# A change to a kernel

A Trainium2 kernel in raw Bass. Each change is traced through the code before it is run; then its result is given, and at the end why.

## The inputs

From the reference program:

~~~python
kernel_name = 'mk_dlrm_tower_d1_rec_r8_82cdd1'
~~~

The reference program's inputs, by name, type and shape:

~~~text
r_dense_x: float32 [2048, 128]
ids: int32 [2048, 26]
tbl_0: float32 [1250, 128]
tbl_1: float32 [1250, 128]
tbl_2: float32 [1250, 128]
tbl_3: float32 [12500, 128]
tbl_4: float32 [1250, 128]
tbl_5: float32 [12500, 128]
tbl_6: float32 [1000, 128]
tbl_7: float32 [125000, 128]
tbl_8: float32 [12500, 128]
tbl_9: float32 [12500, 128]
tbl_10: float32 [12500, 128]
tbl_11: float32 [1000, 128]
tbl_12: float32 [1000, 128]
tbl_13: float32 [1250, 128]
tbl_14: float32 [1000, 128]
tbl_15: float32 [1000, 128]
tbl_16: float32 [12500, 128]
tbl_17: float32 [1000, 128]
tbl_18: float32 [12500, 128]
tbl_19: float32 [12500, 128]
tbl_20: float32 [1250, 128]
tbl_21: float32 [1000, 128]
tbl_22: float32 [1250, 128]
tbl_23: float32 [1250, 128]
tbl_24: float32 [1000, 128]
tbl_25: float32 [1000, 128]
W_top1: float32 [479, 512]
b_top1: float32 [512]
W_top2: float32 [512, 256]
b_top2: float32 [256]
W_top3: float32 [256, 1]
~~~

## The kernel

This version passes the check below.

~~~python
from contextlib import ExitStack
import concourse.bass as bass
import numpy as np
from concourse import mybir
B, D, F = 2048, 128, 27
SIZES = [1250, 1250, 1250, 12500, 1250, 12500, 1000, 125000, 12500, 12500, 12500, 1000, 1000,
         1250, 1000, 1000, 12500, 1000, 12500, 12500, 1250, 1000, 1250, 1250, 1000, 1000]
P = 128
NB, TL, Q, G = 8, 2, 4, 32
C = B // NB
ROWS, CH = 125, 8
NT = 8
RESIDENT = [f for f in range(26) if SIZES[f] == ROWS * CH][:NT]
GATHERED = [f for f in range(26) if f not in RESIDENT]
NG = len(GATHERED)
ORDER = RESIDENT + GATHERED + [26]
FP = 32
H1, H2 = 512, 256
PAIRS = F * (F - 1) // 2
ZI, ZD = 9, 13
ZROWS = ZI * ZD
ZC = PAIRS // ZROWS
def pair_rows():
    flat = [28 * i + d for i in range(F - 1) for d in range(1, ZD + 1)]
    flat += [28 * i + 14 for i in range(PAIRS - len(flat))]
    return flat
def w1_order():
    def row(a, b):
        a, b = min(a, b), max(a, b)
        return a * (F - 1) - a * (a - 1) // 2 + b - a - 1
    rows = [row(ORDER[r // F], ORDER[r % F]) for r in pair_rows()]
    return np.array(rows + list(range(PAIRS, PAIRS + D)))
def build(nc, dense, row_ids, col_ids, tables, w1, b1, w2, b2, w3, y):
    fp32, f32r, i32 = mybir.dt.float32, mybir.dt.float32r, mybir.dt.int32
    ALU, ACT = mybir.AluOpType, mybir.ActivationFunctionType
    scratch = nc.dram_tensor("scratch", (F * F, C), fp32, kind="Internal").ap()
    row_ids_v = row_ids.rearrange("(b q t g) f -> b t g q f", b=NB, q=Q, t=TL)
    dense_v = dense.rearrange("(b q t g) d -> b t g q d", b=NB, q=Q, t=TL)
    with ExitStack() as ctx:
        def sb(name, shape, dt=fp32):
            return ctx.enter_context(nc.sbuf_tensor(name, shape, dt))
        def ps(name, shape, dt=fp32):
            return ctx.enter_context(nc.psum_tensor(name, shape, dt))
        def sem(name):
            return ctx.enter_context(nc.semaphore(name))
        ident = sb("ident", [P, P])
        rowid = sb("rowid", [P, CH])
        ids_all = sb("ids_all", [P, NB, TL, NG], i32)
        idx = sb("idx", [P, TL, NG], i32)
        idb = sb("idb", [P, NT, C], i32)
        stage = sb("stage", [P, 2, CH * D])
        tab_hi = sb("tab_hi", [P, NT, CH, D], f32r)
        tab_lo = sb("tab_lo", [P, NT, CH, D], f32r)
        onehot = sb("onehot", [P, CH, C], f32r)
        rows = sb("rows", [P, TL, NG + 1, D])
        et = sb("et", [P, TL, P, FP])
        zc = sb("zc", [P, F, TL * G])
        z = sb("z", [P, ZC, C])
        z_hi, z_lo = (sb(n, [P, ZC, C], f32r) for n in ("z_hi", "z_lo"))
        dense_hi, dense_lo = (sb(n, [P, C], f32r) for n in ("dense_hi", "dense_lo"))
        w1_hi, w1_lo = (sb(n, [P, ZC + 1, H1], f32r) for n in ("w1_hi", "w1_lo"))
        w2_hi, w2_lo = (sb(n, [P, H1 // P, H2], f32r) for n in ("w2_hi", "w2_lo"))
        w2_stage = sb("w2_stage", [P, H1 // P, H2])
        w3s = sb("w3s", [P, H2 // P])
        b1s = sb("b1s", [P, H1 // P])
        b2s = sb("b2s", [P, H2 // P])
        h1 = sb("h1", [P, H1 // P, C])
        h1_hi, h1_lo = (sb(n, [P, H1 // P, C], f32r) for n in ("h1_hi", "h1_lo"))
        h2 = sb("h2", [P, H2 // P, C])
        ys = sb("ys", [1, C])
        ring_t = [ps(f"ring_t{i}", [P, 512]) for i in range(2)]
        ring_m = [ps(f"ring_m{i}", [P, 512]) for i in range(2)]
        ring_g = [ps(f"ring_g{i}", [P, 8, P]) for i in range(2)]
        l1_bank = [ring_g[1][:, 4 * k:4 * k + 4, :].rearrange("p a c -> p (a c)") for k in range(2)]
        l2_bank, l3_bank = ring_m[1][:, :], ring_m[0][0:1, :]
        def feature(t, slot, n=1):
            return et[:, t, :, slot:slot + n].rearrange("d s f -> d f s")
        memset_done = sem("memset_done")
        consts_ready = sem("consts_ready")
        pad_ready = sem("pad_ready")
        ids0_loaded = sem("ids0_loaded")
        ids_loaded = sem("ids_loaded")
        idx_ready = sem("idx_ready")
        idb_loaded = sem("idb_loaded")
        dense_loaded = [sem(f"dense_loaded{t}") for t in range(TL)]
        gathered = [sem(f"gathered{t}") for t in range(TL)]
        table_loaded = [sem(f"table_loaded{i}") for i in range(2)]
        tiles_begun = sem("tiles_begun")
        weights_loaded = sem("weights_loaded")
        hi_ready = sem("hi_ready")
        lo_ready = sem("lo_ready")
        onehot_ready = sem("onehot_ready")
        onehot_used = sem("onehot_used")
        picked_copied = sem("picked_copied")
        t_full, t_free = sem("t_full"), sem("t_free")
        g_full, g_act, g_dve = sem("g_full"), sem("g_act"), sem("g_dve")
        dense_hi_ready, dense_lo_ready = sem("dense_hi_ready"), sem("dense_lo_ready")
        z_hi_ready, z_lo_ready = sem("z_hi_ready"), sem("z_lo_ready")
        h1_hi_ready, h1_lo_ready = sem("h1_hi_ready"), sem("h1_lo_ready")
        w2_loaded = sem("w2_loaded")
        scratch_written = sem("scratch_written")
        z_loaded = sem("z_loaded")
        l1_full, h1_ready = sem("l1_full"), sem("h1_ready")
        l2_full, h2_ready = sem("l2_full"), sem("h2_ready")
        l3_full, y_ready = sem("l3_full"), sem("y_ready")
        y_stored = sem("y_stored")
        PAIR = NT // 2
        TU = (NG + 1 + 3) // 4
        GU = G // 8
        ZDMA = 4
        STEPS = NT
        T_STEP = 2
        L1_STEP = 4
        def transposed(b, t):
            return (b * TL + t + 1) * TU
        def picked_before_mlp_ends(b):
            return NB * PAIR if isinstance(b, int) and b == NB - 1 else (b + 2) * PAIR
        def g_use(b, t, u):
            return b * (TL * GU) + t * GU + u
        def early(n, depth):
            return isinstance(n, int) and n < depth
        def turns0(b, j):
            first = 5 if early(b, 1) else T_STEP
            return range(TU)[2 * (j - first):2 * (j - first) + 2] if j >= first else []
        def turns1(u):
            return range(TU)[2 * (u - 1):2 * (u - 1) + 2] if u >= 1 else []
        block = ctx.enter_context(nc.Block())
        @block.sync
        def _(sp):
            def load_dense(b, t):
                sp.dma_start(rows[:, t, NG, :], dense_v[b, t]).then_inc(dense_loaded[t], 16)
            def load_idb(b):
                sp.dma_start(idb[:, :, :], col_ids[:, bass.ds(b * C, C)].partition_broadcast(P)).then_inc(idb_loaded, 16)
            def load_table(j):
                if j >= 2:
                    sp.wait_ge(hi_ready, j - 1)
                    sp.wait_ge(lo_ready, j - 1)
                src = tables[RESIDENT[j]].rearrange("(p c) d -> p (c d)", c=CH)
                for rows_ in (slice(0, 112), slice(112, ROWS)):
                    sp.dma_start(stage[rows_, j % 2, :], src[rows_]).then_inc(table_loaded[j % 2], 16)
            for t in range(TL):
                sp.dma_start(ids_all[:, 0, t, :], row_ids_v[0, t]).then_inc(ids0_loaded, 16)
            load_table(0)
            load_idb(0)
            for j in range(1, NT):
                load_table(j)
            for t in range(TL):
                load_dense(0, t)
            with sp.Fori(1, NB) as b:
                for t in range(TL):
                    sp.dma_start(ids_all[:, b, t, :], row_ids_v[b, t]).then_inc(ids_loaded, 16)
            for k in range(ZC + 1):
                if k % 2 == 0:
                    sp.wait_ge(hi_ready, NT - 1 + k // 2)
                    sp.wait_ge(lo_ready, NT - 1 + k // 2)
                n = ZROWS if k < ZC else D
                sp.dma_start(stage[0:n, k // 2, (k % 2) * H1:(k % 2 + 1) * H1],
                             w1[k * ZROWS:k * ZROWS + n]).then_inc(table_loaded[k // 2], 16)
            sp.dma_start(w2_stage[:, :, :], w2.rearrange("(k p) n -> p k n", p=P)).then_inc(w2_loaded, 16)
            sp.dma_start(w3s[:, :], w3).then_inc(weights_loaded, 16)
            sp.dma_start(b1s[:, :], b1).then_inc(weights_loaded, 16)
            sp.dma_start(b2s[:, :], b2).then_inc(weights_loaded, 16)
            def store_y(b):
                sp.wait_ge(y_ready, b + 1)
                sp.dma_start(y[bass.ds(b * C, C), :].rearrange("s o -> o s"), ys[:, :]).then_inc(y_stored, 16)
            def exchange(b):
                sp.wait_ge(g_act, (b + 1) * TL * GU)
                sp.wait_ge(g_dve, (b + 1) * TL * GU)
                if not early(b, 1):
                    sp.wait_ge(z_loaded, b * ZDMA * 16)
                for q in range(Q):
                    sp.dma_start(scratch.rearrange("(i j) c -> i j c", j=F)[:, :, q * TL * G:(q + 1) * TL * G],
                                 zc[32 * q:32 * q + F, :, :]).then_inc(scratch_written, 16)
                sp.wait_ge(scratch_written, (b + 1) * Q * 16)
                if not early(b, 1):
                    sp.wait_ge(z_lo_ready, b)
                base = scratch[0:1, :].offset
                for k in range(ZC):
                    n = min(ZI, F - 1 - ZI * k)
                    src = bass.AP(scratch.tensor, base + (28 * ZI * k + 1) * C, [[28 * C, n], [C, ZD], [1, C]])
                    sp.dma_start(z[0:n * ZD, k, :], src).then_inc(z_loaded, 16)
                src = bass.AP(scratch.tensor, base + 14 * C, [[28 * C, ZD], [1, C]])
                sp.dma_start(z[ZROWS - ZD:ZROWS, ZC - 1, :], src).then_inc(z_loaded, 16)
            def next_inputs(b):
                sp.wait_ge(onehot_ready, b * NT * CH)
                load_idb(b)
                for t in range(TL):
                    sp.wait_ge(t_full, transposed(b - 1, t))
                    load_dense(b, t)
            next_inputs(1)
            exchange(0)
            with sp.Fori(1, NB - 1) as b:
                next_inputs(b + 1)
                exchange(b)
                store_y(b - 1)
            exchange(NB - 1)
            store_y(NB - 2)
            store_y(NB - 1)
            sp.wait_ge(y_stored, NB * 16)
        @block.gpsimd
        def _(pool):
            def gather(t, indices):
                for k, f in enumerate(GATHERED):
                    pool.indirect_dma_start(
                        out=rows[:, t, k, :], out_offset=None, in_=tables[f],
                        in_offset=bass.IndirectOffsetOnAxis(ap=indices[:, k:k + 1], axis=0),
                    ).then_inc(gathered[t], 16)
            pool.memset(ident[:, :], 0.0).then_inc(memset_done, 1)
            pool.iota(rowid[:, :], pattern=[[1, CH]], base=0, channel_multiplier=CH,
                      allow_small_or_imprecise_dtypes=True).then_inc(consts_ready, 1)
            pool.wait_ge(memset_done, 1)
            pool.affine_select(out=ident[:, :], in_=ident[:, :], compare_op=ALU.not_equal, fill=1.0,
                               base=0, pattern=[[-1, P]], channel_multiplier=1).then_inc(consts_ready, 1)
            pool.wait_ge(ids0_loaded, TL * 16)
            for t in range(TL):
                gather(t, ids_all[:, 0, t, :])
            pool.wait_ge(ids_loaded, (NB - 1) * TL * 16)
            with pool.Fori(1, NB) as b:
                for t in range(TL):
                    pool.wait_ge(gathered[t], b * NG * 16)
                    pool.wait_ge(t_full, transposed(b - 1, t))
                    pool.tensor_copy(idx[:, t, :], ids_all[:, b, t, :]).then_inc(idx_ready, 1)
                    pool.wait_ge(idx_ready, (b - 1) * TL + t + 1)
                    pool.sem_inc(tiles_begun, 1)
                    gather(t, idx[:, t, :])
        @block.tensor
        def _(pe):
            def pick_rows(b, j):
                if j % 2 == 0 and not early(b * PAIR + j // 2, 2):
                    pe.wait_ge(picked_copied, b * PAIR + j // 2 - 1)
                if j == 0 and not early(b, 2):
                    pe.wait_ge(y_ready, b - 1)
                if early(b, 1):
                    pe.wait_ge(hi_ready, j + 1)
                    pe.wait_ge(lo_ready, j + 1)
                out = ring_m[(j // 2) % 2][:, (j % 2) * C:(j % 2 + 1) * C]
                for c in range(CH):
                    pe.wait_ge(onehot_ready, (b * NT + j) * CH + c + 1)
                    nc.tensor.matmul(out, tab_hi[0:ROWS, j, c, :], onehot[0:ROWS, c, :], start=(c == 0), stop=False)
                    nc.tensor.matmul(out, tab_lo[0:ROWS, j, c, :], onehot[0:ROWS, c, :],
                                     start=False, stop=(c == CH - 1)).then_inc(onehot_used, 1)
            def transpose_rows(b, t, u):
                if u == 0:
                    pe.wait_ge(gathered[t], (b + 1) * NG * 16)
                    pe.wait_ge(dense_loaded[t], (b + 1) * 16)
                n = (b * TL + t) * TU + u
                if not early(n, 2):
                    pe.wait_ge(t_free, n - 1)
                for f in range(4 * u, min(4 * u + 4, NG + 1)):
                    last = nc.tensor.transpose(ring_t[(t * TU + u) % 2][:, (f % 4) * P:(f % 4 + 1) * P],
                                               rows[:, t, f, :], ident[:, :])
                last.then_inc(t_full, 1)
            def products(b, t):
                pe.wait_ge(t_free, transposed(b, t))
                pe.wait_ge(picked_copied, (b + 1) * PAIR)
                for u in range(GU):
                    if t == 0:
                        for v in turns1(u):
                            transpose_rows(b, 1, v)
                    n = g_use(b, t, u)
                    if not early(n, 2):
                        pe.wait_ge(g_act, n - 1)
                        pe.wait_ge(g_dve, n - 1)
                    if t == 0 and not early(b, 1):
                        if u == 1:
                            layer2(b - 1)
                        if u == 2:
                            layer3(b - 1)
                    for k in range(8):
                        four = et[:, t, (8 * u + k) * Q:(8 * u + k + 1) * Q, :]
                        last = nc.tensor.matmul(ring_g[u % 2][:, k, 0:Q * F], four.rearrange("d s f -> d (s f)"),
                                                four[:, :, 0:F], start=True, stop=True)
                    last.then_inc(g_full, 1)
            def times(out, w_hi, w_lo, x_hi, x_lo, start, stop):
                nc.tensor.matmul(out, w_hi, x_lo, start=start, stop=False)
                nc.tensor.matmul(out, w_lo, x_hi, start=False, stop=False)
                return nc.tensor.matmul(out, w_hi, x_hi, start=False, stop=stop)
            def layer1(b, o):
                if o == 0:
                    pe.wait_ge(z_lo_ready, b + 1)
                    pe.wait_ge(dense_lo_ready, (b + 1) * TL)
                    pe.wait_ge(g_act, (b + 1) * TL * GU)
                    pe.wait_ge(g_dve, (b + 1) * TL * GU)
                out, cols = l1_bank[o // 2][:, (o % 2) * C:(o % 2 + 1) * C], slice(o * P, (o + 1) * P)
                for i in range(ZC + 1):
                    n = ZROWS if i < ZC else D
                    x_hi, x_lo = (z_hi[0:n, i, :], z_lo[0:n, i, :]) if i < ZC else (dense_hi[:, :], dense_lo[:, :])
                    last = times(out, w1_hi[0:n, i, cols], w1_lo[0:n, i, cols], x_hi, x_lo, i == 0, i == ZC)
                if o % 2 == 1:
                    last.then_inc(l1_full, 1)
            def layer2(b):
                pe.wait_ge(h1_lo_ready, (b + 1) * 2)
                pe.wait_ge(picked_copied, picked_before_mlp_ends(b))
                for o in range(H2 // P):
                    for i in range(H1 // P):
                        cols = slice(o * P, (o + 1) * P)
                        last = times(l2_bank[:, o * C:(o + 1) * C], w2_hi[:, i, cols], w2_lo[:, i, cols],
                                     h1_hi[:, i, :], h1_lo[:, i, :], i == 0, i == H1 // P - 1)
                last.then_inc(l2_full, 1)
            def layer3(b):
                pe.wait_ge(h2_ready, b + 1)
                for i in range(H2 // P):
                    last = nc.tensor.matmul(l3_bank[:, 0:C], w3s[:, i:i + 1], h2[:, i, :],
                                            start=(i == 0), stop=(i == H2 // P - 1))
                last.then_inc(l3_full, 1)
            pe.wait_ge(pad_ready, 1)
            pe.wait_ge(consts_ready, 2)
            def one_block(b):
                for j in range(STEPS):
                    for u in turns0(b, j):
                        transpose_rows(b, 0, u)
                    pick_rows(b, j)
                    if j >= L1_STEP and not early(b, 1):
                        layer1(b - 1, j - L1_STEP)
                for t in range(TL):
                    products(b, t)
            one_block(0)
            pe.wait_ge(weights_loaded, 3 * 16)
            pe.wait_ge(lo_ready, NT + 3)
            with pe.Fori(1, NB) as b:
                one_block(b)
            for o in range(H1 // P):
                layer1(NB - 1, o)
            layer2(NB - 1)
            layer3(NB - 1)
        @block.scalar
        def _(act):
            def copy_picked(b, jj):
                act.wait_ge(onehot_used, (b * NT + 2 * jj + 2) * CH)
                src = ring_m[jj % 2][:, :].rearrange("d (h q t g) -> d h q t g", h=2, q=Q, t=TL)
                for t in range(TL):
                    out = et[:, t, :, 2 * jj:2 * jj + 2].rearrange("d (g q) f -> d f q g", q=Q)
                    last = nc.scalar.copy(out, src[:, :, :, t, :])
                last.then_inc(picked_copied, 1)
            def copy_transposed(b, t, u):
                act.wait_ge(t_full, (b * TL + t) * TU + u + 1)
                nf = min(4, NG + 1 - 4 * u)
                nc.scalar.copy(feature(t, NT + 4 * u, nf),
                               ring_t[(t * TU + u) % 2][:, 0:nf * P].rearrange("d (f s) -> d f s", f=nf)).then_inc(t_free, 1)
            def copy_products(b, t):
                if t == 0 and not early(b, 1):
                    act.wait_ge(scratch_written, b * Q * 16)
                for u in range(GU):
                    if t == 0:
                        for v in turns1(u):
                            copy_transposed(b, 1, v)
                    if t == 0 and not early(b, 1):
                        if u == 1:
                            relu2(b - 1)
                        if u == 2:
                            copy_y(b - 1)
                    act.wait_ge(g_full, g_use(b, t, u) + 1)
                    for q in (0, 1):
                        last = nc.scalar.copy(
                            zc[32 * q:32 * q + F, :, t * G + 8 * u:t * G + 8 * u + 8].rearrange("i j s -> i s j"),
                            ring_g[u % 2][32 * q:32 * q + F, :, F * q:F * (q + 1)])
                    last.then_inc(g_act, 1)
            def relu1(b, k):
                act.wait_ge(l1_full, b * 2 + k + 1)
                if k == 0 and not early(b, 1):
                    act.wait_ge(h1_lo_ready, b * 2)
                for o in (2 * k, 2 * k + 1):
                    last = nc.scalar.activation(h1[:, o, :], l1_bank[k][:, (o % 2) * C:(o % 2 + 1) * C], ACT.Relu,
                                                bias=b1s[:, o:o + 1])
                last.then_inc(h1_ready, 1)
            def relu2(b):
                act.wait_ge(l2_full, b + 1)
                for o in range(H2 // P):
                    last = nc.scalar.activation(h2[:, o, :], l2_bank[:, o * C:(o + 1) * C], ACT.Relu, bias=b2s[:, o:o + 1])
                last.then_inc(h2_ready, 1)
            def copy_y(b):
                act.wait_ge(l3_full, b + 1)
                if not early(b, 1):
                    act.wait_ge(y_stored, b * 16)
                nc.scalar.copy(ys[0:1, :], l3_bank[:, 0:C]).then_inc(y_ready, 1)
            def step(b, j):
                for u in turns0(b, j):
                    copy_transposed(b, 0, u)
                if j % 2 == 1:
                    copy_picked(b, j // 2)
                if j in (L1_STEP + 1, L1_STEP + 3) and not early(b, 1):
                    relu1(b - 1, (j - L1_STEP) // 2)
            for j in range(NT):
                act.wait_ge(table_loaded[j % 2], 32 * (j // 2 + 1))
                nc.scalar.copy(tab_hi[0:ROWS, j, :, :].rearrange("p c d -> p (c d)"), stage[0:ROWS, j % 2, :]).then_inc(hi_ready, 1)
                if j >= 1:
                    step(0, j - 1)
            step(0, NT - 1)
            for t in range(TL):
                copy_products(0, t)
            for k in range(2):
                act.wait_ge(table_loaded[k], 32 * (NT // 2 + 1))
                for c in (2 * k, 2 * k + 1):
                    n = ZROWS if c < ZC else D
                    last = nc.scalar.copy(w1_hi[0:n, c, :], stage[0:n, k, (c % 2) * H1:(c % 2 + 1) * H1])
                last.then_inc(hi_ready, 1)
            act.wait_ge(w2_loaded, 16)
            nc.scalar.copy(w2_hi[:, :, :], w2_stage[:, :, :]).then_inc(hi_ready, 1)
            act.wait_ge(weights_loaded, 3 * 16)
            with act.Fori(1, NB) as b:
                for j in range(STEPS):
                    step(b, j)
                for t in range(TL):
                    copy_products(b, t)
            for k in range(2):
                relu1(NB - 1, k)
            relu2(NB - 1)
            copy_y(NB - 1)
        @block.vector
        def _(dve):
            def compare(b, j, chunks=range(CH)):
                if j == 0 and chunks[0] == 0:
                    dve.wait_ge(idb_loaded, (b + 1) * 16)
                for c in chunks:
                    n = (b * NT + j) * CH + c
                    if not early(n, CH):
                        dve.wait_ge(onehot_used, n - CH + 1)
                    nc.vector.tensor_scalar(onehot[0:ROWS, c, :], idb[0:ROWS, j, :],
                                            rowid[0:ROWS, c:c + 1], None, ALU.is_equal).then_inc(onehot_ready, 1)
            def split_dense(b, t):
                dve.wait_ge(t_free, transposed(b, t))
                if t == 0 and not early(b, 1):
                    dve.wait_ge(l1_full, b * 2)
                src = et[:, t, :, F - 1].rearrange("d (g q) -> d q g", q=Q)
                hi, lo = (x[:, :].rearrange("d (q t g) -> d q t g", q=Q, t=TL)[:, :, t, :] for x in (dense_hi, dense_lo))
                nc.vector.tensor_copy(hi, src).then_inc(dense_hi_ready, 1)
                dve.wait_ge(dense_hi_ready, b * TL + t + 1)
                nc.vector.tensor_tensor(lo, src, hi.bitcast(fp32), ALU.subtract).then_inc(dense_lo_ready, 1)
            def split_z(b):
                dve.wait_ge(z_loaded, (b + 1) * ZDMA * 16)
                if not early(b, 1):
                    dve.wait_ge(l1_full, b * 2)
                src, hi, lo = (x[0:ZROWS, :, :].rearrange("p k c -> p (k c)") for x in (z, z_hi, z_lo))
                nc.vector.tensor_copy(hi, src).then_inc(z_hi_ready, 1)
                dve.wait_ge(z_hi_ready, b + 1)
                nc.vector.tensor_tensor(lo, src, hi.bitcast(fp32), ALU.subtract).then_inc(z_lo_ready, 1)
            def split_h1(b, k):
                dve.wait_ge(h1_ready, b * 2 + k + 1)
                if k == 0 and not early(b, 1):
                    dve.wait_ge(l2_full, b)
                src, hi, lo = (x[:, 2 * k:2 * k + 2, :].rearrange("p k c -> p (k c)") for x in (h1, h1_hi, h1_lo))
                nc.vector.tensor_copy(hi, src).then_inc(h1_hi_ready, 1)
                dve.wait_ge(h1_hi_ready, b * 2 + k + 1)
                nc.vector.tensor_tensor(lo, src, hi.bitcast(fp32), ALU.subtract).then_inc(h1_lo_ready, 1)
            def copy_products(b, t, ahead=True):
                if t == 0 and not early(b, 1):
                    dve.wait_ge(scratch_written, b * Q * 16)
                for u in range(GU):
                    if t == TL - 1 and ahead:
                        compare(b + 1, 0, range(u * CH // GU, (u + 1) * CH // GU))
                    dve.wait_ge(g_full, g_use(b, t, u) + 1)
                    for q in (2, 3):
                        last = nc.vector.tensor_copy(
                            zc[32 * q:32 * q + F, :, t * G + 8 * u:t * G + 8 * u + 8].rearrange("i j s -> i s j"),
                            ring_g[u % 2][32 * q:32 * q + F, :, F * q:F * (q + 1)])
                    last.then_inc(g_dve, 1)
            nc.vector.memset(et[:, :, :, F:FP], 0.0).then_inc(pad_ready, 1)
            dve.wait_ge(consts_ready, 2)
            for j in range(NT):
                dve.wait_ge(hi_ready, j + 1)
                nc.vector.tensor_tensor(tab_lo[0:ROWS, j, :, :].rearrange("p c d -> p (c d)"), stage[0:ROWS, j % 2, :],
                                        tab_hi[0:ROWS, j, :, :].rearrange("p c d -> p (c d)").bitcast(fp32),
                                        ALU.subtract).then_inc(lo_ready, 1)
                compare(0, j)
            for t in range(TL):
                split_dense(0, t)
                copy_products(0, t)
            for k in range(2):
                dve.wait_ge(hi_ready, NT + k + 1)
                for c in (2 * k, 2 * k + 1):
                    n = ZROWS if c < ZC else D
                    last = nc.vector.tensor_tensor(w1_lo[0:n, c, :], stage[0:n, k, (c % 2) * H1:(c % 2 + 1) * H1],
                                                   w1_hi[0:n, c, :].bitcast(fp32), ALU.subtract)
                last.then_inc(lo_ready, 1)
            dve.wait_ge(hi_ready, NT + 3)
            nc.vector.tensor_tensor(w2_lo[:, :, :], w2_stage[:, :, :], w2_hi[:, :, :].bitcast(fp32),
                                    ALU.subtract).then_inc(lo_ready, 1)
            def rest_of_block(b, ahead):
                for j in range(1, STEPS):
                    compare(b, j)
                    if j == L1_STEP:
                        split_z(b - 1)
                split_h1(b - 1, 0)
                for t in range(TL):
                    split_dense(b, t)
                    if t == 0:
                        split_h1(b - 1, 1)
                    copy_products(b, t, ahead)
            with dve.Fori(1, NB - 1) as b:
                rest_of_block(b, True)
            rest_of_block(NB - 1, False)
            split_z(NB - 1)
            for k in range(2):
                split_h1(NB - 1, k)
def kernel(**inputs):
    import concourse.bacc as _bacc
    from concourse.bass_utils import run_bass_kernel_spmd as _run
    nc = _bacc.Bacc("TRN2", target_bir_lowering=False, num_devices=1)
    arrays, args = {}, {}
    def give(name, a):
        a = np.ascontiguousarray(a)
        arrays[f"in_{name}"] = a
        args[name] = nc.dram_tensor(f"in_{name}", a.shape, mybir.dt.from_np(a.dtype), kind="ExternalInput").ap()
        return args[name]
    tables = [give(f"tbl_{f}", inputs[f"tbl_{f}"]) for f in range(26)]
    dense = give("r_dense_x", inputs["r_dense_x"])
    ids = np.asarray(inputs["ids"])
    row_ids = give("row_ids", ids[:, GATHERED])
    col_ids = give("col_ids", ids[:, RESIDENT].T)
    w1 = give("W_top1", np.asarray(inputs["W_top1"])[w1_order()])
    w2 = give("W_top2", inputs["W_top2"])
    b1, b2, w3 = (give(n, np.asarray(inputs[n]).reshape(-1, P).T) for n in ("b_top1", "b_top2", "W_top3"))
    y = nc.dram_tensor("out_y", (B, 1), mybir.dt.float32, kind="ExternalOutput").ap()
    build(nc, dense, row_ids, col_ids, tables, w1, b1, w2, b2, w3, y)
    r = _run(nc, [arrays], core_ids=[0])
    return r.results[0]["out_y"]
~~~

## The check

Each version is built for the chip and then run in the instruction-level simulator with its race detector on. The run must end, and the outputs must be finite and agree with the reference within bounds. A version can fail by a data race, a semaphore race, a deadlock, NaN or inf, wrong values, a read of memory that it has not written, or a refusal by the build. The simulator fills memory that was never written with NaN and refuses most reads of bytes that still belong to an earlier tile. The race detector takes semaphore waits and drains, with what follows from them, as order. Queue order serves between TensorE's matmuls and transposes, except in the row-tile case below; on another engine it does not order a compute instruction's write after an earlier compute instruction's read, whatever the distance. It also counts as data races, when nothing orders them, two engines on one PSUM bank and 32-partition quadrant, reads included; two matmuls from different row tiles of one tiling mode into one bank and quadrant; and two Pool instructions in which different Q7 cores both read or both write the same 16 partitions, the cores being counted from each operand's start partition. A wait on an engine's compute instruction covers its earlier compute instructions. Most reads of SBUF or PSUM bytes last written under another tensor's name are refused, padding included.

## Change 1, to the kernel above

~~~diff
--- before.py
+++ after.py
@@ -109,8 +109,8 @@
         GU = G // 8
         ZDMA = 4
         STEPS = NT
-        T_STEP = 2
-        L1_STEP = 4
+        T_STEP = 5
+        L1_STEP = 6
         def transposed(b, t):
             return (b * TL + t + 1) * TU
         def picked_before_mlp_ends(b):
@@ -119,18 +119,20 @@
             return b * (TL * GU) + t * GU + u
         def early(n, depth):
             return isinstance(n, int) and n < depth
-        def turns0(b, j):
-            first = 5 if early(b, 1) else T_STEP
-            return range(TU)[2 * (j - first):2 * (j - first) + 2] if j >= first else []
-        def turns1(u):
-            return range(TU)[2 * (u - 1):2 * (u - 1) + 2] if u >= 1 else []
+        def turns0(j):
+            return range(TU)[2 * (j - T_STEP):2 * (j - T_STEP) + 2] if j >= T_STEP else []
+        def turns1(b, t, u):
+            if early(b, 1):
+                return range(TU) if (t, u) == (1, 0) else []
+            return range(TU)[2 * (u - 1):2 * (u - 1) + 2] if t == 0 and u >= 1 else []
         block = ctx.enter_context(nc.Block())
         @block.sync
         def _(sp):
             def load_dense(b, t):
                 sp.dma_start(rows[:, t, NG, :], dense_v[b, t]).then_inc(dense_loaded[t], 16)
             def load_idb(b):
-                sp.dma_start(idb[:, :, :], col_ids[:, bass.ds(b * C, C)].partition_broadcast(P)).then_inc(idb_loaded, 16)
+                for tabs in (slice(0, 1), slice(1, NT)):
+                    sp.dma_start(idb[:, tabs, :], col_ids[tabs, bass.ds(b * C, C)].partition_broadcast(P)).then_inc(idb_loaded, 16)
             def load_table(j):
                 if j >= 2:
                     sp.wait_ge(hi_ready, j - 1)
@@ -142,10 +144,12 @@
                 sp.dma_start(ids_all[:, 0, t, :], row_ids_v[0, t]).then_inc(ids0_loaded, 16)
             load_table(0)
             load_idb(0)
-            for j in range(1, NT):
-                load_table(j)
+            load_table(1)
             for t in range(TL):
                 load_dense(0, t)
+            for j in range(2, NT):
+                load_table(j)
+            sp.dma_start(w2_stage[:, :, :], w2.rearrange("(k p) n -> p k n", p=P)).then_inc(w2_loaded, 16)
             with sp.Fori(1, NB) as b:
                 for t in range(TL):
                     sp.dma_start(ids_all[:, b, t, :], row_ids_v[b, t]).then_inc(ids_loaded, 16)
@@ -156,7 +160,6 @@
                 n = ZROWS if k < ZC else D
                 sp.dma_start(stage[0:n, k // 2, (k % 2) * H1:(k % 2 + 1) * H1],
                              w1[k * ZROWS:k * ZROWS + n]).then_inc(table_loaded[k // 2], 16)
-            sp.dma_start(w2_stage[:, :, :], w2.rearrange("(k p) n -> p k n", p=P)).then_inc(w2_loaded, 16)
             sp.dma_start(w3s[:, :], w3).then_inc(weights_loaded, 16)
             sp.dma_start(b1s[:, :], b1).then_inc(weights_loaded, 16)
             sp.dma_start(b2s[:, :], b2).then_inc(weights_loaded, 16)
@@ -173,7 +176,7 @@
                                  zc[32 * q:32 * q + F, :, :]).then_inc(scratch_written, 16)
                 sp.wait_ge(scratch_written, (b + 1) * Q * 16)
                 if not early(b, 1):
-                    sp.wait_ge(z_lo_ready, b)
+                    sp.wait_ge(z_lo_ready, b * ZC)
                 base = scratch[0:1, :].offset
                 for k in range(ZC):
                     n = min(ZI, F - 1 - ZI * k)
@@ -251,20 +254,22 @@
                                                rows[:, t, f, :], ident[:, :])
                 last.then_inc(t_full, 1)
             def products(b, t):
-                pe.wait_ge(t_free, transposed(b, t))
-                pe.wait_ge(picked_copied, (b + 1) * PAIR)
+                if t == 0:
+                    pe.wait_ge(t_free, transposed(b, 0))
+                    pe.wait_ge(picked_copied, (b + 1) * PAIR)
                 for u in range(GU):
-                    if t == 0:
-                        for v in turns1(u):
-                            transpose_rows(b, 1, v)
+                    for v in turns1(b, t, u):
+                        transpose_rows(b, 1, v)
+                    if t == 1 and u == 0:
+                        pe.wait_ge(t_free, transposed(b, 1))
                     n = g_use(b, t, u)
                     if not early(n, 2):
                         pe.wait_ge(g_act, n - 1)
                         pe.wait_ge(g_dve, n - 1)
                     if t == 0 and not early(b, 1):
-                        if u == 1:
+                        if u == 2:
                             layer2(b - 1)
-                        if u == 2:
+                        if u == 3:
                             layer3(b - 1)
                     for k in range(8):
                         four = et[:, t, (8 * u + k) * Q:(8 * u + k + 1) * Q, :]
@@ -277,15 +282,17 @@
                 return nc.tensor.matmul(out, w_hi, x_hi, start=False, stop=stop)
             def layer1(b, o):
                 if o == 0:
-                    pe.wait_ge(z_lo_ready, b + 1)
+                    pe.wait_ge(lo_ready, NT + 3)
                     pe.wait_ge(dense_lo_ready, (b + 1) * TL)
                     pe.wait_ge(g_act, (b + 1) * TL * GU)
                     pe.wait_ge(g_dve, (b + 1) * TL * GU)
                 out, cols = l1_bank[o // 2][:, (o % 2) * C:(o % 2 + 1) * C], slice(o * P, (o + 1) * P)
-                for i in range(ZC + 1):
+                for i in [ZC, *range(ZC)]:
                     n = ZROWS if i < ZC else D
+                    if o == 0 and i < ZC:
+                        pe.wait_ge(z_lo_ready, b * ZC + i + 1)
                     x_hi, x_lo = (z_hi[0:n, i, :], z_lo[0:n, i, :]) if i < ZC else (dense_hi[:, :], dense_lo[:, :])
-                    last = times(out, w1_hi[0:n, i, cols], w1_lo[0:n, i, cols], x_hi, x_lo, i == 0, i == ZC)
+                    last = times(out, w1_hi[0:n, i, cols], w1_lo[0:n, i, cols], x_hi, x_lo, i == ZC, i == ZC - 1)
                 if o % 2 == 1:
                     last.then_inc(l1_full, 1)
             def layer2(b):
@@ -307,16 +314,16 @@
             pe.wait_ge(consts_ready, 2)
             def one_block(b):
                 for j in range(STEPS):
-                    for u in turns0(b, j):
+                    for u in turns0(j):
                         transpose_rows(b, 0, u)
                     pick_rows(b, j)
                     if j >= L1_STEP and not early(b, 1):
-                        layer1(b - 1, j - L1_STEP)
+                        for o in (0, 1):
+                            layer1(b - 1, 2 * (j - L1_STEP) + o)
                 for t in range(TL):
                     products(b, t)
             one_block(0)
             pe.wait_ge(weights_loaded, 3 * 16)
-            pe.wait_ge(lo_ready, NT + 3)
             with pe.Fori(1, NB) as b:
                 one_block(b)
             for o in range(H1 // P):
@@ -337,17 +344,27 @@
                 nf = min(4, NG + 1 - 4 * u)
                 nc.scalar.copy(feature(t, NT + 4 * u, nf),
                                ring_t[(t * TU + u) % 2][:, 0:nf * P].rearrange("d (f s) -> d f s", f=nf)).then_inc(t_free, 1)
+            def weight_hi(u):
+                if u == 0:
+                    act.wait_ge(w2_loaded, 16)
+                    nc.scalar.copy(w2_hi[:, :, :], w2_stage[:, :, :]).then_inc(hi_ready, 1)
+                elif u <= 2:
+                    k = u - 1
+                    act.wait_ge(table_loaded[k], 32 * (NT // 2 + 1))
+                    for c in (2 * k, 2 * k + 1):
+                        n = ZROWS if c < ZC else D
+                        last = nc.scalar.copy(w1_hi[0:n, c, :], stage[0:n, k, (c % 2) * H1:(c % 2 + 1) * H1])
+                    last.then_inc(hi_ready, 1)
             def copy_products(b, t):
                 if t == 0 and not early(b, 1):
                     act.wait_ge(scratch_written, b * Q * 16)
                 for u in range(GU):
-                    if t == 0:
-                        for v in turns1(u):
-                            copy_transposed(b, 1, v)
+                    for v in turns1(b, t, u):
+                        copy_transposed(b, 1, v)
                     if t == 0 and not early(b, 1):
-                        if u == 1:
+                        if u == 2:
                             relu2(b - 1)
-                        if u == 2:
+                        if u == 3:
                             copy_y(b - 1)
                     act.wait_ge(g_full, g_use(b, t, u) + 1)
                     for q in (0, 1):
@@ -355,6 +372,8 @@
                             zc[32 * q:32 * q + F, :, t * G + 8 * u:t * G + 8 * u + 8].rearrange("i j s -> i s j"),
                             ring_g[u % 2][32 * q:32 * q + F, :, F * q:F * (q + 1)])
                     last.then_inc(g_act, 1)
+                    if early(b, 1) and t == 0:
+                        weight_hi(u)
             def relu1(b, k):
                 act.wait_ge(l1_full, b * 2 + k + 1)
                 if k == 0 and not early(b, 1):
@@ -374,12 +393,14 @@
                     act.wait_ge(y_stored, b * 16)
                 nc.scalar.copy(ys[0:1, :], l3_bank[:, 0:C]).then_inc(y_ready, 1)
             def step(b, j):
-                for u in turns0(b, j):
+                for u in turns0(j):
                     copy_transposed(b, 0, u)
+                if j == L1_STEP + 1 and not early(b, 1):
+                    relu1(b - 1, 0)
                 if j % 2 == 1:
                     copy_picked(b, j // 2)
-                if j in (L1_STEP + 1, L1_STEP + 3) and not early(b, 1):
-                    relu1(b - 1, (j - L1_STEP) // 2)
+                if j == L1_STEP + 1 and not early(b, 1):
+                    relu1(b - 1, 1)
             for j in range(NT):
                 act.wait_ge(table_loaded[j % 2], 32 * (j // 2 + 1))
                 nc.scalar.copy(tab_hi[0:ROWS, j, :, :].rearrange("p c d -> p (c d)"), stage[0:ROWS, j % 2, :]).then_inc(hi_ready, 1)
@@ -388,14 +409,6 @@
             step(0, NT - 1)
             for t in range(TL):
                 copy_products(0, t)
-            for k in range(2):
-                act.wait_ge(table_loaded[k], 32 * (NT // 2 + 1))
-                for c in (2 * k, 2 * k + 1):
-                    n = ZROWS if c < ZC else D
-                    last = nc.scalar.copy(w1_hi[0:n, c, :], stage[0:n, k, (c % 2) * H1:(c % 2 + 1) * H1])
-                last.then_inc(hi_ready, 1)
-            act.wait_ge(w2_loaded, 16)
-            nc.scalar.copy(w2_hi[:, :, :], w2_stage[:, :, :]).then_inc(hi_ready, 1)
             act.wait_ge(weights_loaded, 3 * 16)
             with act.Fori(1, NB) as b:
                 for j in range(STEPS):
@@ -409,8 +422,8 @@
         @block.vector
         def _(dve):
             def compare(b, j, chunks=range(CH)):
-                if j == 0 and chunks[0] == 0:
-                    dve.wait_ge(idb_loaded, (b + 1) * 16)
+                if j <= 1 and chunks[0] == 0:
+                    dve.wait_ge(idb_loaded, (2 * b + 1 + j) * 16)
                 for c in chunks:
                     n = (b * NT + j) * CH + c
                     if not early(n, CH):
@@ -430,10 +443,11 @@
                 dve.wait_ge(z_loaded, (b + 1) * ZDMA * 16)
                 if not early(b, 1):
                     dve.wait_ge(l1_full, b * 2)
-                src, hi, lo = (x[0:ZROWS, :, :].rearrange("p k c -> p (k c)") for x in (z, z_hi, z_lo))
-                nc.vector.tensor_copy(hi, src).then_inc(z_hi_ready, 1)
-                dve.wait_ge(z_hi_ready, b + 1)
-                nc.vector.tensor_tensor(lo, src, hi.bitcast(fp32), ALU.subtract).then_inc(z_lo_ready, 1)
+                for k in range(ZC):
+                    src, hi, lo = (x[0:ZROWS, k, :] for x in (z, z_hi, z_lo))
+                    nc.vector.tensor_copy(hi, src).then_inc(z_hi_ready, 1)
+                    dve.wait_ge(z_hi_ready, b * ZC + k + 1)
+                    nc.vector.tensor_tensor(lo, src, hi.bitcast(fp32), ALU.subtract).then_inc(z_lo_ready, 1)
             def split_h1(b, k):
                 dve.wait_ge(h1_ready, b * 2 + k + 1)
                 if k == 0 and not early(b, 1):
@@ -442,6 +456,19 @@
                 nc.vector.tensor_copy(hi, src).then_inc(h1_hi_ready, 1)
                 dve.wait_ge(h1_hi_ready, b * 2 + k + 1)
                 nc.vector.tensor_tensor(lo, src, hi.bitcast(fp32), ALU.subtract).then_inc(h1_lo_ready, 1)
+            def weight_lo(u):
+                if u <= 2:
+                    dve.wait_ge(hi_ready, NT + u + 1)
+                if u == 0:
+                    nc.vector.tensor_tensor(w2_lo[:, :, :], w2_stage[:, :, :], w2_hi[:, :, :].bitcast(fp32),
+                                            ALU.subtract).then_inc(lo_ready, 1)
+                elif u <= 2:
+                    k = u - 1
+                    for c in (2 * k, 2 * k + 1):
+                        n = ZROWS if c < ZC else D
+                        last = nc.vector.tensor_tensor(w1_lo[0:n, c, :], stage[0:n, k, (c % 2) * H1:(c % 2 + 1) * H1],
+                                                       w1_hi[0:n, c, :].bitcast(fp32), ALU.subtract)
+                    last.then_inc(lo_ready, 1)
             def copy_products(b, t, ahead=True):
                 if t == 0 and not early(b, 1):
                     dve.wait_ge(scratch_written, b * Q * 16)
@@ -454,31 +481,23 @@
                             zc[32 * q:32 * q + F, :, t * G + 8 * u:t * G + 8 * u + 8].rearrange("i j s -> i s j"),
                             ring_g[u % 2][32 * q:32 * q + F, :, F * q:F * (q + 1)])
                     last.then_inc(g_dve, 1)
+                    if early(b, 1) and t == 0:
+                        weight_lo(u)
             nc.vector.memset(et[:, :, :, F:FP], 0.0).then_inc(pad_ready, 1)
             dve.wait_ge(consts_ready, 2)
             for j in range(NT):
+                compare(0, j)
                 dve.wait_ge(hi_ready, j + 1)
                 nc.vector.tensor_tensor(tab_lo[0:ROWS, j, :, :].rearrange("p c d -> p (c d)"), stage[0:ROWS, j % 2, :],
                                         tab_hi[0:ROWS, j, :, :].rearrange("p c d -> p (c d)").bitcast(fp32),
                                         ALU.subtract).then_inc(lo_ready, 1)
-                compare(0, j)
             for t in range(TL):
                 split_dense(0, t)
                 copy_products(0, t)
-            for k in range(2):
-                dve.wait_ge(hi_ready, NT + k + 1)
-                for c in (2 * k, 2 * k + 1):
-                    n = ZROWS if c < ZC else D
-                    last = nc.vector.tensor_tensor(w1_lo[0:n, c, :], stage[0:n, k, (c % 2) * H1:(c % 2 + 1) * H1],
-                                                   w1_hi[0:n, c, :].bitcast(fp32), ALU.subtract)
-                last.then_inc(lo_ready, 1)
-            dve.wait_ge(hi_ready, NT + 3)
-            nc.vector.tensor_tensor(w2_lo[:, :, :], w2_stage[:, :, :], w2_hi[:, :, :].bitcast(fp32),
-                                    ALU.subtract).then_inc(lo_ready, 1)
             def rest_of_block(b, ahead):
                 for j in range(1, STEPS):
                     compare(b, j)
-                    if j == L1_STEP:
+                    if j == L1_STEP - 1:
                         split_z(b - 1)
                 split_h1(b - 1, 0)
                 for t in range(TL):
~~~

### Trace

**1. Hunks in order.**
- `T_STEP` goes 2→5 and `L1_STEP` 4→6: PE and ACT positions of `ring_t` transposes and `l1_bank` work.
- `turns0(j)` and `turns1(b, t, u)`: in block 0, all t=1 transposes move to (t, u) = (1, 0).
- `load_idb`: two DMAs (table 0, tables 1..7) on `idb_loaded`.
- Dense loads and `w2_stage` are issued earlier.
- `exchange`: `z_lo_ready` is counted per chunk, `b * ZC`.
- `products`: `t_free` wait split by t; `layer2`/`layer3` move from u=1/2 to u=2/3.
- `layer1`: `lo_ready` wait moves in, dense chunk goes first, per-chunk `z_lo_ready` waits; two o's per step.
- ACT: `weight_hi` inside block 0's products; `relu2`/`copy_y` at u=2/3; `relu1` 0 and 1 both at step 7, around `copy_picked`.
- DVE: `compare` waits `(2*b+1+j)*16`; `split_z` per chunk; `weight_lo`; `compare(0, j)` before `tab_lo`; `split_z` after step 5.

**2. Constants.** `SIZES` holds nine 1000s and eight are taken, so NG=18 and TU=(18+1+3)//4=5. Also PAIR=4, GU=4, PAIRS=351, ZC=3. `turns0` gives j=5: 0,1; j=6: 2,3; j=7: 4. `turns1` for b≥1 gives u=1: 0,1; u=2: 2,3; u=3: 4. All five units are covered on PE and ACT alike.

**3. `load_idb` and its waits.** Each call issues two DMAs back to back: `idb[:, 0:1, :]`, then `idb[:, 1:8, :]`, both `.then_inc(idb_loaded, 16)`, with no wait between them. For block 0, DVE now executes `dve.wait_ge(idb_loaded, 16)` before `compare(0, 0)` and 32 before `compare(0, 1)`. Can 16 be reached by increments other than the first DMA's? The final value is 32, and both DMAs are in flight. The Trainium skill's page "DMA: Bandwidth & Descriptors" says that a DMA's 16 increments come from up to 16 engines finishing independently, that completion is not FIFO per issuing engine, and that two DMAs in flight sharing one semaphore let a wait for the first pass early. Eight increments from each DMA, or sixteen with some from the second, satisfy the wait while part of `idb[:, 0, :]` is still unwritten. Nothing printed closes this: SP puts no wait between the two. The wait can be met by different increments.

**4. Does another wait rescue it?** Before `compare(0, 0)` DVE has only `consts_ready` ≥ 2, from Pool. `hi_ready` comes after the compare now and concerns tables only. For b=1, `next_inputs(1)` again issues both together, and DVE waits for 48 and then 64, so the situation repeats. The wait for 32 (or 64) is sound, being the full sum. Other shared semaphores were checked for contrast: `table_loaded` is waited for at 32 per pair, `scratch_written` at 64 per block, `z_loaded` at 64, `weights_loaded` at 48 and `ids0_loaded` at 32. All are full sums; only `idb_loaded` is waited for at a partial sum.

**5. Block 0 order.** `compare(0, j)` needs `onehot_used` from pick j-1, which needs `hi_ready` and `lo_ready` ≥ j. `tab_lo` j-1 precedes `compare(0, j)` on DVE, and `hi_ready` j comes before ACT's `step(0, j-1)`. No cycle. At (1, 0), PE transposes, ACT copies the same five before its `g_full` wait, and DVE's `split_dense(0, 1)` waits for `t_free` 10. That count does not depend on DVE's later work.

**6. Weights.** `hi_ready` becomes 9 (w2), 10 and 11 (w1); `weight_lo(u)` waits 9, 10, 11. The w1 loads into `stage` wait for 7 and 8, which are table counts, so the moved w2 increment does not satisfy them falsely. `layer1` waits `lo_ready` 11 before any w1 use, and PE reaches `layer2` after that, so w2_lo is covered too.

**7. `layer1` accumulation.** The order is [3, 0, 1, 2], start at `i == ZC`, stop at `i == ZC - 1`. Each o finishes before the next starts in the same bank, and the first half's finished values only need reading. For o=0 the chunk waits are `b*3 + i + 1`, up to `3(b+1)`; later o's follow on PE. `split_z(b-1)` runs after `compare(b, 5)`, before `compare(b, 6)`, so PE's `layer1` at j=6 gets its operands without a cycle.

**8. `l1_bank` reuse after moving `layer2`.** `l1_bank[1]` is `ring_g[1][:, 4:8, :]`, the second bank of that 4096-byte-per-partition tensor. PE writes it in `layer1` at j=7, ACT reads it in `relu1(b-1, 1)`, and `products(b, 0)` rewrites it at u=1, k=4..7. Which PE wait now covers the read? For b=1, `picked_copied` ≥ 8 is met by `copy_picked(1, 3)`, which ACT executes before `relu1(0, 1)`. At u=1 the transposes need `t_free` 14 and 15; 15 is reached by t=0's last copy, also earlier. For n=9, `g_act` and `g_dve` ≥ 8 are block 0 counts. `gathered` and `dense_loaded` do not depend on `relu1`. The former cover, `layer2`'s `h1_lo_ready` wait ahead of u=1's matmuls, now sits at u=2. So the PE write and the ACT read of this bank are unordered: a second fault, a data race in block 1. `l1_bank[0]` is covered, because `relu1(0, 0)` precedes `copy_picked(1, 3)`.

**9. Remaining places.** `et[:, t, :, 26]` is rewritten at u=4 in the next block. The picks of that block wait for DVE compares issued after both `split_dense` calls, so its readers are done. `h2` and `l2_bank` move together on PE and ACT by one u, and `layer3` still waits `h2_ready`. `exchange` waits `z_lo_ready` 3b, the sum for blocks 0..b-1, so `z` is not overwritten early.

**10. Weighing.** Two faults stand. The partial wait on `idb_loaded` sits before the first compare of block 0, on every run, with both DMAs issued unordered. The `l1_bank[1]` race comes only in block 1. The earlier fault is a wait that increments of two DMAs can meet, so the forecast is a semaphore race on `idb_loaded`, with the PSUM data race as the next candidate.

Verdict before the run: it fails with a semaphore race (chance of passing: 3 in 100).

### Result

The version failed with a semaphore race.

~~~text
SemaphoreRace: DVE (I-1832) waits for semaphore $106 idb_loaded >= 16, which can be met by SP (I-56) (incremented it to 16) and also by SP (I-57) (incremented it to 32): on hardware the wait may pass after either.
~~~

## Trying a fix

Step 3 found it: SP's I-56 and I-57 both raise $106 `idb_loaded` (to 16 and 32) while DVE's I-1832 waits for 16. Here each DMA gets its own semaphore. Step 8's `l1_bank[1]` overwrite needs a `h1_ready` wait on PE; both are mended here.

~~~diff
--- before.py
+++ after.py
@@ -82,5 +82,5 @@
         ids_loaded = sem("ids_loaded")
         idx_ready = sem("idx_ready")
-        idb_loaded = sem("idb_loaded")
+        idb_loaded = [sem(f"idb_loaded{k}") for k in range(2)]
         dense_loaded = [sem(f"dense_loaded{t}") for t in range(TL)]
         gathered = [sem(f"gathered{t}") for t in range(TL)]
@@ -132,6 +132,6 @@
                 sp.dma_start(rows[:, t, NG, :], dense_v[b, t]).then_inc(dense_loaded[t], 16)
             def load_idb(b):
-                for tabs in (slice(0, 1), slice(1, NT)):
-                    sp.dma_start(idb[:, tabs, :], col_ids[tabs, bass.ds(b * C, C)].partition_broadcast(P)).then_inc(idb_loaded, 16)
+                for k, tabs in enumerate((slice(0, 1), slice(1, NT))):
+                    sp.dma_start(idb[:, tabs, :], col_ids[tabs, bass.ds(b * C, C)].partition_broadcast(P)).then_inc(idb_loaded[k], 16)
             def load_table(j):
                 if j >= 2:
@@ -263,4 +263,6 @@
                     if t == 1 and u == 0:
                         pe.wait_ge(t_free, transposed(b, 1))
+                    if t == 0 and u == 1 and not early(b, 1):
+                        pe.wait_ge(h1_ready, b * 2)
                     n = g_use(b, t, u)
                     if not early(n, 2):
@@ -424,5 +426,5 @@
             def compare(b, j, chunks=range(CH)):
                 if j <= 1 and chunks[0] == 0:
-                    dve.wait_ge(idb_loaded, (2 * b + 1 + j) * 16)
+                    dve.wait_ge(idb_loaded[j], (b + 1) * 16)
                 for c in chunks:
                     n = (b * NT + j) * CH + c
~~~

Each `idb_loaded` semaphore now has one DMA per block, and the next block's load waits for `onehot_ready`, so it follows the DVE wait. `h1_ready` reaches 2b with `relu1(b - 1, 1)`, which ACT issues before it needs `g_full` of block b, so the new wait closes no cycle. One more semaphore fits. What remains is the risk of a further fault hidden in the moved transposes or weights, which the recount did not show. Chance of passing: 88 in 100.

The patched version passed the check.

The run confirms that the patched version is free of the `idb_loaded` race under the check; it was not run on a chip. The patch cures that fault and keeps the split load. It adds one order: PE's u=1 products now wait for `relu1(b - 1, 1)`. Both hunks went into one run, so no run shows by itself that the `h1_ready` wait is needed; that rests on the code.

## Why change 1 failed

The rule that decides is the one on the Trainium skill's DMA page: two DMAs in flight together on one semaphore can fill each other's count, so a wait below their full sum does not show that either has landed. Before the change each block had one DMA and the wait `(b + 1) * 16`, which was that sum.

A chip would be exposed too: DVE could compare `idb` bytes that had not landed and pick wrong rows. That page records stale reads on trn2 from such sharing; this kernel on a chip is not run.

The trace in hindsight. The forecast was right, and step 3 decided it: 16 of a possible 32, with two unordered DMAs.

Step 4's "only `idb_loaded` is waited for at a partial sum" holds for the semaphores that DMAs increment, but is too wide as worded. `layer1` also waits for `z_lo_ready` at `b * ZC + i + 1`, so 1 and 2 of block 0's 3. Those increments are ordered on DVE by the `z_hi_ready` wait between successive subtracts, so they differ from the DMA case.

The message does not test step 8's race on `l1_bank[1]`. By the code that race stands: `t_free` 15, `picked_copied` 8 and `g_act` 8 are all reached before `relu1(0, 1)`. The same order recurs for every later b, so step 10's "only in block 1" should read "from block 1 on". The patched version closes it with `pe.wait_ge(h1_ready, b * 2)` at u=1.

To carry over. When one DMA is split into several on one semaphore, check every wait for a value below the sum of those in flight. Such a wait does not show that the first part has landed. Either each separately awaited part gets its own semaphore, or the later part is issued only after a wait that shows the earlier part has landed.
